# A change to a kernel

A Trainium2 kernel in raw Bass. Each change is traced through the code before it is run; then its result is given, and at the end why.

## The inputs

From the reference program:

~~~python
kernel_name = 'mk_dlrm_tower_d1_rec_r8_4ba464'
~~~

The reference program's inputs, by name, type and shape:

~~~text
r_dense_x: float32 [512, 128]
ids: int32 [512, 26]
tbl_0: float32 [125000, 128]
tbl_1: float32 [1000, 128]
tbl_2: float32 [1250, 128]
tbl_3: float32 [1250, 128]
tbl_4: float32 [1250, 128]
tbl_5: float32 [1000, 128]
tbl_6: float32 [1250, 128]
tbl_7: float32 [1000, 128]
tbl_8: float32 [1250, 128]
tbl_9: float32 [1000, 128]
tbl_10: float32 [12500, 128]
tbl_11: float32 [12500, 128]
tbl_12: float32 [1000, 128]
tbl_13: float32 [12500, 128]
tbl_14: float32 [1250, 128]
tbl_15: float32 [1250, 128]
tbl_16: float32 [12500, 128]
tbl_17: float32 [12500, 128]
tbl_18: float32 [1000, 128]
tbl_19: float32 [1250, 128]
tbl_20: float32 [12500, 128]
tbl_21: float32 [1250, 128]
tbl_22: float32 [12500, 128]
tbl_23: float32 [12500, 128]
tbl_24: float32 [1000, 128]
tbl_25: float32 [1000, 128]
W_top1: float32 [479, 512]
b_top1: float32 [512]
W_top2: float32 [512, 256]
b_top2: float32 [256]
W_top3: float32 [256, 1]
~~~

## The kernel

This version passes the check below.

~~~python
from contextlib import ExitStack
import concourse.bass as bass
from concourse import mybir
F32 = mybir.dt.float32
F16 = mybir.dt.float16
BF16 = mybir.dt.bfloat16
U32 = mybir.dt.uint32
I32 = mybir.dt.int32
I16 = mybir.dt.int16
ALU = mybir.AluOpType
ACT = mybir.ActivationFunctionType
P = 128
BATCH = 512
D = 128
TILES = BATCH // P
NTAB = 26
NVEC = NTAB + 1
SLOTS = 32
FIRST = 7
FEW = [(a, g) for g in range(FIRST) for a in range(g)]
QUAD = 4
NCOL = NVEC - FIRST
PART_COLS = NCOL // 4
BATCH_AT = [0, 48, 96, P]
BATCHES = len(BATCH_AT) - 1
SPARE = SLOTS - NVEC
FEW_PER_CHUNK = 4 * SPARE
FEW_CHUNKS = -(-len(FEW) // FEW_PER_CHUNK)
FEW_COLS = (FEW_CHUNKS - 1) * P + SLOTS
FEW_PARTS = 3
FEW_GO = len(FEW) // FEW_PARTS
ALONE = 3
assert len(FEW) == FEW_PARTS * FEW_GO and FEW_CHUNKS == 2 and len(FEW) - FEW_PER_CHUNK <= SPARE
GRAM_ROWS = SLOTS * (QUAD - 1) + NVEC
H1, H2 = 512, 256
HC1 = H1 // P
BANK = 512
WARM_UP = 8
RING = 3
HOT = [1, 5, 7, 9, 12, 18, 24]
HOT_ROWS = 1000
HOT_PARTS = 125
CHUNKS = HOT_ROWS // HOT_PARTS
PADDED_ROWS = P * CHUNKS
COLD = [f for f in range(NTAB) if f not in HOT]
GROUP_SIZES = [3, 4, 4, 4, 2, 1, 1]
LATE_HOT = 25
ROW_GROUP = 5
IDS_A_LOAD = 32
ROWS_FIRST = 64
LATE_TILE = 2
SLOT_FIELD = [NTAB] + COLD + HOT
LOOKUPS = HOT + [LATE_HOT]
assert COLD[-1] == LATE_HOT
TURNED = 1 + len(COLD)
GROUPS = [list(range(1 + sum(GROUP_SIZES[:g]), 1 + sum(GROUP_SIZES[:g + 1]))) for g in range(len(GROUP_SIZES))]
assert GROUPS[-1] == [TURNED - 1] and GROUPS[ROW_GROUP] == [TURNED - 2]
NG = len(GROUPS)
def groups_of(t):
    return NG if t < LATE_TILE else NG - 1
FEW_AFTER = 2
TURNS_AFTER = [[[1], [2, 3], [4, 5], [6]], [[1, 2], [3, 4], [5], []], [[1, 2], [3], [5], [4]]]
ORDER = [None, range(NG), range(NG - 1), [0] + [g for after in TURNS_AFTER[2] for g in after]]
EARLY_TURNS = [[], [0], [1], [2, 3], [4, 5, 6], []]
def build(nc, x, x_t, ids, row_ids, hot_ids_in, hot_tables, tables, w1_pairs, w1_dense, b1, w2, b2, w3, out):
    n_hot = len(HOT)
    n_look = len(LOOKUPS)
    assert all(t.shape[0] == PADDED_ROWS for t in hot_tables)
    with ExitStack() as ctx:
        def sb(name, shape, dt):
            return ctx.enter_context(nc.sbuf_tensor(name, shape, dt))
        def psum(name, shape, dt=F32):
            return ctx.enter_context(nc.psum_tensor(name, shape, dt))
        def sem(name):
            return ctx.enter_context(nc.semaphore(name))
        idx = sb("idx", [P, TILES, NTAB], U32)
        rows = sb("rows", [P, TILES, TURNED, D], F32)
        ident = sb("ident", [P, P], F32)
        XT = sb("XT", [P, BATCH, SLOTS], F32)
        denseT = sb("denseT", [P, BATCH], F32)
        few = sb("few", [P, TILES, FEW_COLS], F32)
        few_prod = sb("few_prod", [P, 2, D], F32)
        PAIRS = sb("PAIRS", [P, PART_COLS, BATCH], F32)
        W1P = sb("W1P", [P, PART_COLS, H1], F32)
        W1D = sb("W1D", [P, H1], F32)
        W2 = sb("W2", [P, HC1, H2], F32)
        W3 = sb("W3", [P, H2], F32)
        B1 = sb("B1", [P, HC1], F32)
        B2 = sb("B2", [P, H2], F32)
        h1 = sb("h1", [P, HC1, P], F32)
        h2 = sb("h2", [P, H2], F32)
        h2_prod = sb("h2_prod", [P, H2], F32)
        y = sb("y", [P, TILES], F32)
        hot_tab = [sb(f"hot_tab{i}", [P, CHUNKS * D], F32) for i in range(RING)]
        hot_rest = [sb(f"hot_rest{i}", [P, CHUNKS * D], F32) for i in range(2)]
        hot_low = [sb(f"hot_low{i}", [P, CHUNKS * D], BF16) for i in range(2)]
        hot_ids = sb("hot_ids", [P, n_look, BATCH], I16)
        onehot = [sb(f"onehot{i}", [P, CHUNKS, BATCH], BF16) for i in range(2)]
        first_row_i = sb("first_row_i", [P, 1], I32)
        first_row = sb("first_row", [P, 1], F32)
        turn_ps = [psum(f"turn_ps{i}", [P, BANK]) for i in range(2)]
        gram_ps = psum("gram_ps", [P, 4, BANK])
        h1_ps = psum("h1_ps", [P, HC1, P])
        h2_ps = psum("h2_ps", [P, BANK])
        idx_in = sem("idx_in")
        dense_in = sem("dense_in")
        dense_t_in = sem("dense_t_in")
        dense_placed = sem("dense_placed")
        w1_in = sem("w1_in")
        w2_in = sem("w2_in")
        bias_in = sem("bias_in")
        w3_in = sem("w3_in")
        hot_in = [sem(f"hot_in{i}") for i in range(RING)]
        ids_first_in = sem("ids_first_in")
        ids_next_in = sem("ids_next_in")
        ids_rest_in = sem("ids_rest_in")
        rows_fetched = sem("rows_fetched")
        gathered = [sem(f"gathered{g}") for g in range(NG)]
        ident_zero = sem("ident_zero")
        ident_ready = sem("ident_ready")
        iota_ready = sem("iota_ready")
        first_row_ready = sem("first_row_ready")
        padding_clear = sem("padding_clear")
        few_cleared = sem("few_cleared")
        rest_ready = sem("rest_ready")
        low_ready = sem("low_ready")
        onehot_ready = sem("onehot_ready")
        turned = sem("turned")
        turn_read = {"act": sem("turn_read_act"), "dve": sem("turn_read_dve")}
        gram_ready = sem("gram_ready")
        few_step = sem("few_step")
        pairs_zero = sem("pairs_zero")
        pairs_act = sem("pairs_act")
        pairs_dve = sem("pairs_dve")
        h1_sum = sem("h1_sum")
        h1_ready = sem("h1_ready")
        h2_sum = sem("h2_sum")
        h2_biased = sem("h2_biased")
        h1_ready_dve = sem("h1_ready_dve")
        y_ready = sem("y_ready")
        stored = sem("stored")
        block = ctx.enter_context(nc.Block())
        last_hot = ("hot", n_hot - 1, 1, TILES)
        late_hot = ("hot", n_hot, LATE_TILE, TILES)
        fills = []
        for n in range(n_hot - 1):
            fills += [("hot", n, 0, TILES)] + [("turn", 0, g) for g in EARLY_TURNS[n]]
        fills.append(("hot", n_hot - 1, 0, 1))
        n_first = len(fills)
        fills.append(("turn", 1, 0))
        for t in range(TILES):
            fills.append(("few", t))
            if t == 0:
                fills.append(last_hot)
            if t < TILES - 1:
                fills += [("turn", t + 1, g) for g in ORDER[t + 1] if t or g]
            if t == LATE_TILE - 1:
                fills.append(late_hot)
        fill_no = {item: i for i, item in enumerate(fills)}
        reader = ["act" if i < n_first or item in (last_hot, late_hot) or (item[0] == "turn" and item[2] % 2 == 0) else "dve"
                  for i, item in enumerate(fills)]
        few_bank = {t: turn_ps[fill_no[("few", t)] % 2] for t in range(TILES)}
        other_bank = turn_ps[1 - fill_no[("few", TILES - 1)] % 2]
        def fill_bank(i):
            early = [turn_ps[0][:], turn_ps[1][:], gram_ps[:, 0, :], gram_ps[:, 1, :]]
            return early[i % 4] if i < n_first else turn_ps[i % 2][:]
        def bank_before(i):
            if i < n_first:
                return i - 4
            return max([j for j in range(n_first) if j % 4 == i % 2], default=-1) if i - 2 < n_first else i - 2
        def wait_emptied(eng, upto):
            for who in ("act", "dve"):
                count = reader[:upto + 1].count(who)
                if count:
                    eng.wait_ge(turn_read[who], count)
        def fills_for_tile(t):
            return max(i for i, item in enumerate(fills)
                       if (item[2] <= t < item[3] if item[0] == "hot" else item[0] == "turn" and item[1] == t))
        def hot_done(n):
            return max(i for i, item in enumerate(fills) if item[:2] == ("hot", n)) + 1
        def gather_count(g):
            return len(GROUPS[g])
        def load_hot(eng, n):
            if n >= RING:
                eng.wait_ge(turned, hot_done(n - RING))
            eng.dma_start(hot_tab[n % RING][:], hot_tables[n].rearrange("(p c) d -> p (c d)", c=CHUNKS)) \
                .then_inc(hot_in[n % RING], 16)
        @block.sync
        def _(sp):
            def fetch_rows(lo, hi):
                s = GROUPS[ROW_GROUP][0]
                table = tables[SLOT_FIELD[s]]
                for a in range(lo, hi, IDS_A_LOAD):
                    _, picked = nc.values_load_multi_w_load_instructions(
                        row_ids[0:1, a:a + IDS_A_LOAD], engines=[mybir.EngineType.SP], min_val=0,
                        max_val=table.shape[0] - 1,
                        skip_runtime_bounds_check_because="the lookup's ids are rows of their table by definition")
                    for k, row in enumerate(picked):
                        sp.dma_start(rows[a + k:a + k + 1, TILES - 1, s, :], table[bass.ds(row, 1), :]) \
                            .then_inc(rows_fetched, 16)
            load_hot(sp, 0)
            sp.dma_start(hot_ids[:, 1:3, :], hot_ids_in[:, 1:3, :]).then_inc(ids_next_in, 16)
            load_hot(sp, 1)
            sp.dma_start(rows[:, :, 0, :], x.rearrange("(p t) d -> p t d", t=TILES)).then_inc(dense_in, 16)
            sp.dma_start(hot_ids[:, 3:n_look, :], hot_ids_in[:, 3:n_look, :]).then_inc(ids_rest_in, 16)
            sp.dma_start(denseT[:], x_t).then_inc(dense_t_in, 16)
            load_hot(sp, 2)
            fetch_rows(0, ROWS_FIRST)
            sp.dma_start(W1P[:], w1_pairs).then_inc(w1_in, 16)
            sp.dma_start(W1D[:], w1_dense).then_inc(w1_in, 16)
            sp.dma_start(B1[:], b1).then_inc(bias_in, 16)
            sp.dma_start(B2[:], b2).then_inc(w3_in, 16)
            sp.dma_start(W2[:], w2.rearrange("(c p) n -> p c n", p=P)).then_inc(w2_in, 16)
            sp.dma_start(W3[:], w3).then_inc(w3_in, 16)
            fetch_rows(ROWS_FIRST, P)
            sp.wait_ge(y_ready, TILES)
            sp.dma_start(out.rearrange("(p t) o -> p (t o)", t=TILES), y[:]).then_inc(stored, 16)
            sp.wait_ge(stored, 16)
        @block.gpsimd
        def _(pool):
            pool.wait_ge(ident_zero, 1)
            pool.affine_select(out=ident[:], in_=ident[:], compare_op=ALU.not_equal, fill=1.0, base=0,
                               pattern=[[-1, P]], channel_multiplier=1).then_inc(ident_ready, 1)
            pool.iota(first_row_i[:], pattern=[[1, 1]], base=0, channel_multiplier=-CHUNKS).then_inc(iota_ready, 1)
            nc.gpsimd.memset(few[:], 0.0).then_inc(few_cleared, 1)
            pool.wait_ge(idx_in, 16)
            for t in range(TILES):
                for g in range(groups_of(t)):
                    if t == TILES - 1 and g == ROW_GROUP:
                        continue
                    if t:
                        pool.wait_ge(gathered[g], 16 * gather_count(g) * t)
                    for s in GROUPS[g]:
                        f = SLOT_FIELD[s]
                        pool.indirect_dma_start(
                            rows[:, t, s, :], None, tables[f],
                            bass.IndirectOffsetOnAxis(ap=idx[:, t, f:f + 1], axis=0)) \
                            .then_inc(gathered[g], 16)
        def empty_bank(eng, copy, i):
            eng.wait_ge(turned, i + 1)
            ps = fill_bank(i)
            item = fills[i]
            if item[0] == "hot":
                _, n, a, b = item
                slot = TURNED + n if n < n_hot else TURNED - 1
                copy(XT[:, a * P:b * P, slot], ps[:, 0:(b - a) * P]).then_inc(turn_read[reader[i]], 1)
                return
            _, t, g = item
            s0, n = GROUPS[g][0], len(GROUPS[g])
            here = slice(t * P, (t + 1) * P)
            copy(XT[:, here, s0:s0 + n],
                 ps[:, 0:n * P].rearrange("d (f s) -> d s f", f=n)).then_inc(turn_read[reader[i]], 1)
        def h1_out(t, n):
            if t == TILES - 1:
                return [h1_ps[:, 0, :], gram_ps[:, 2, 0:P], other_bank[:, 0:P], few_bank[t][:, 0:P]][n]
            return h1_ps[:, n, :]
        def move_pairs(eng, copy, t, i, quads, done):
            eng.wait_ge(gram_ready, BATCHES * t + i + 1)
            fours = (BATCH_AT[i + 1] - BATCH_AT[i]) // (2 * QUAD)
            banks = gram_ps[:, 2 * (i % 2):2 * (i % 2) + 2, 0:fours * QUAD * NCOL]
            b0, b1 = t * P + BATCH_AT[i], t * P + BATCH_AT[i + 1]
            for j in quads:
                for s in range(4):
                    cols = slice(j * NCOL + s * PART_COLS, j * NCOL + (s + 1) * PART_COLS)
                    src = banks[32 * j:32 * j + NVEC].rearrange("a k (q n) -> a k q n", q=fours)[:, :, :, cols]
                    dst = PAIRS[32 * s:32 * s + NVEC, :, b0:b1] \
                        .rearrange("a n (k q j) -> a k q j n", q=fours, j=QUAD)[:, :, :, j, :]
                    last = copy(dst, src)
            last.then_inc(done, 1)
        @block.scalar
        def _(act):
            def copy(dst, src):
                return nc.scalar.copy(dst, src)
            def relu1(t, n):
                nc.scalar.activation(h1[:, n, :], h1_out(t, n), ACT.Relu,
                                     bias=B1[:, n:n + 1]).then_inc(h1_ready, 1)
            def zero_pairs(a, b):
                zeros = few[:, 0:1, 0:P].broadcast_to([P, b - a, P])
                for c in range(TILES):
                    cols = slice(c * P, (c + 1) * P)
                    last = nc.scalar.activation(PAIRS[:, a:b, cols], zeros, ACT.Identity)
                last.then_inc(pairs_zero, 1)
            act.dma_start(idx[:], ids).then_inc(idx_in, 16)
            act.dma_start(hot_ids[:, 0, :], hot_ids_in[:, 0, :]).then_inc(ids_first_in, 16)
            act.wait_ge(few_cleared, 1)
            zero_pairs(0, PART_COLS // 2)
            zero_pairs(PART_COLS // 2, PART_COLS)
            nc.scalar.activation(XT[:, :, NVEC:SLOTS], few[:, 0:1, 0:SPARE].broadcast_to([P, BATCH, SPARE]),
                                 ACT.Identity).then_inc(padding_clear, 1)
            act.wait_ge(dense_t_in, 16)
            copy(XT[:, :, 0], denseT[:]).then_inc(dense_placed, 1)
            for i in range(n_first):
                empty_bank(act, copy, i)
                if fills[i][0] == "hot" and RING <= fills[i][1] + RING < n_look:
                    load_hot(act, fills[i][1] + RING)
            def first_layer(t):
                if t == 0:
                    act.wait_ge(bias_in, 16)
                act.wait_ge(h1_sum, t + 1)
                for n in range(HC1):
                    relu1(t, n)
            empty_bank(act, copy, fill_no[("turn", 1, 0)])
            for t in range(TILES):
                for i in range(BATCHES):
                    move_pairs(act, copy, t, i, (0, 1), pairs_act)
                if t == 0:
                    empty_bank(act, copy, fill_no[last_hot])
                if t == TILES - 1:
                    break
                for g in range(0 if t else 2, groups_of(t + 1), 2):
                    empty_bank(act, copy, fill_no[("turn", t + 1, g)])
                if t == LATE_TILE - 1:
                    empty_bank(act, copy, fill_no[late_hot])
                first_layer(t)
            for n in (0, 2):
                act.wait_ge(h1_sum, t + n + 1)
                relu1(t, n)
        @block.vector
        def _(dve):
            def copy(dst, src):
                return nc.vector.tensor_copy(dst, src)
            def few_pairs(t, part):
                if part == 0:
                    dve.wait_ge(few_cleared, 1)
                    if t == 0:
                        dve.wait_ge(pairs_zero, 2)
                    dve.wait_ge(dense_in, 16)
                for g in range(NG):
                    if GROUPS[g][0] < FIRST:
                        dve.wait_ge(gathered[g], 16 * gather_count(g) * (t + 1))
                for i in range(part * FEW_GO, (part + 1) * FEW_GO):
                    a, g = FEW[i]
                    step = len(FEW) * t + i
                    if step and step % ALONE == 0:
                        dve.wait_ge(few_step, step)
                    elif step >= 2:
                        dve.wait_ge(few_step, step - 1)
                    col = few_place(i)[1] * P + few_place(i)[0]
                    nc.vector.tensor_tensor_reduce(
                        out=few_prod[:, step % 2, :], in0=rows[:, t, a, :], in1=rows[:, t, g, :], scale=1.0,
                        scalar=0.0, op0=ALU.mult, op1=ALU.add,
                        accum_out=few[:, t, col:col + 1]).then_inc(few_step, 1)
            def add_few(t):
                here = slice(t * P, (t + 1) * P)
                dve.wait_ge(pairs_act, BATCHES * (t + 1))
                dve.wait_ge(pairs_dve, BATCHES * (t + 1))
                dve.wait_ge(turned, fill_no[("few", t)] + 1)
                nc.vector.tensor_tensor(PAIRS[:, 0, here], PAIRS[:, 0, here], few_bank[t][:, 0:P], ALU.add)
                nc.vector.tensor_tensor(PAIRS[0:SLOTS, 1, here], PAIRS[0:SLOTS, 1, here],
                                        few_bank[t][0:SLOTS, P:2 * P], ALU.add).then_inc(turn_read["dve"], 1)
            def relu_dve(t, n):
                dve.wait_ge(h1_sum, t + n + 1)
                nc.vector.tensor_scalar(h1[:, n, :], h1_out(t, n), B1[:, n:n + 1], 0.0,
                                        ALU.add, ALU.max).then_inc(h1_ready_dve, 1)
            def finish(t):
                dve.wait_ge(h2_sum, t + 1)
                if t:
                    dve.wait_ge(y_ready, t)
                else:
                    dve.wait_ge(w3_in, 32)
                nc.vector.tensor_tensor(h2[:], h2_ps[:, 0:H2], B2[:], ALU.add).then_inc(h2_biased, 1)
                dve.wait_ge(h2_biased, t + 1)
                nc.vector.scalar_tensor_tensor(h2_prod[:], h2[:], 0.0, W3[:], ALU.max, ALU.mult,
                                               accum_out=y[:, t:t + 1]).then_inc(y_ready, 1)
            nc.vector.memset(ident[:], 0.0).then_inc(ident_zero, 1)
            dve.wait_ge(iota_ready, 1)
            copy(first_row[:], first_row_i[:]).then_inc(first_row_ready, 1)
            def prepare_table(n, samples):
                b = n % 2
                part = slice(0, HOT_PARTS)
                tab = hot_tab[n % RING][part, :]
                if n >= 2:
                    dve.wait_ge(turned, hot_done(n - 2))
                dve.wait_ge([ids_first_in, ids_next_in, ids_next_in, ids_rest_in][min(n, 3)], 16)
                for k in range(CHUNKS):
                    nc.vector.tensor_scalar(onehot[b][part, k, samples], hot_ids[part, n, samples],
                                            first_row[part, 0:1], float(k),
                                            ALU.add, ALU.is_equal).then_inc(onehot_ready, 1)
                dve.wait_ge(hot_in[n % RING], 16 * (n // RING + 1))
                high = tab.bitcast(BF16)[:, 1::2]
                nc.vector.tensor_tensor(hot_rest[b][part, :], tab, high, ALU.subtract).then_inc(rest_ready, 1)
                dve.wait_ge(rest_ready, n + 1)
                mid = hot_rest[b][part, :].bitcast(BF16)[:, 1::2]
                nc.vector.tensor_tensor(hot_low[b][part, :], hot_rest[b][part, :], mid,
                                        ALU.subtract).then_inc(low_ready, 1)
            dve.wait_ge(first_row_ready, 1)
            for n in range(n_hot):
                prepare_table(n, slice(0, BATCH))
            for part in range(FEW_PARTS):
                few_pairs(0, part)
            for t in range(TILES):
                for i in range(BATCHES):
                    move_pairs(dve, copy, t, i, (2, 3), pairs_dve)
                add_few(t)
                if t:
                    finish(t - 1)
                if t == TILES - 1:
                    break
                for part in range(FEW_PARTS):
                    few_pairs(t + 1, part)
                    empty_bank(dve, copy, fill_no[("turn", t + 1, 2 * part + 1)])
                if t == LATE_TILE - 2:
                    prepare_table(n_hot, slice(LATE_TILE * P, BATCH))
            dve.wait_ge(bias_in, 16)
            relu_dve(t, 1)
            relu_dve(t, 3)
            finish(t)
        @block.tensor
        def _(pe):
            pe.wait_ge(ident_ready, 1)
            for _ in range(WARM_UP):
                nc.tensor.matmul(h2_ps[:, 0:P], ident[:], ident[:], start=True, stop=True)
            def bank_free(i):
                if bank_before(i) >= 0:
                    wait_emptied(pe, bank_before(i))
            def fill(item):
                i = fill_no[item]
                ps = fill_bank(i)
                bank_free(i)
                if item[0] == "hot":
                    _, n, lo, hi = item
                    b = n % 2
                    ps = ps[:, 0:(hi - lo) * P]
                    part = slice(0, HOT_PARTS)
                    words = [hot_tab[n % RING][part, :].bitcast(BF16), hot_rest[b][part, :].bitcast(BF16)]
                    pe.wait_ge(hot_in[n % RING], 16 * (n // RING + 1))
                    for which in range(3):
                        if which == 1:
                            pe.wait_ge(rest_ready, n + 1)
                        if which == 2:
                            pe.wait_ge(low_ready, n + 1)
                        for k in range(CHUNKS):
                            if which == 0:
                                pe.wait_ge(onehot_ready, CHUNKS * n + k + 1)
                            if which < 2:
                                w = words[which][:, 2 * k * D + 1:2 * (k + 1) * D:2]
                            else:
                                w = hot_low[b][part, k * D:(k + 1) * D]
                            last = nc.tensor.matmul(ps, w, onehot[b][part, k, lo * P:hi * P],
                                                    start=(which == 0 and k == 0), stop=(which == 2 and k == CHUNKS - 1))
                    last.then_inc(turned, 1)
                    return
                _, t, g = item
                if t == TILES - 1 and g == ROW_GROUP:
                    pe.wait_ge(rows_fetched, 16 * P)
                else:
                    pe.wait_ge(gathered[g], 16 * gather_count(g) * (t + 1))
                for k, s in enumerate(GROUPS[g]):
                    last = nc.tensor.transpose(ps[:, k * P:(k + 1) * P], rows[:, t, s, :], ident[:])
                last.then_inc(turned, 1)
            def turn_few(t):
                i = fill_no[("few", t)]
                bank_free(i)
                pe.wait_ge(few_step, len(FEW) * (t + 1))
                nc.tensor.transpose(few_bank[t][:, 0:P], few[:, t, 0:P], ident[:])
                nc.tensor.transpose(few_bank[t][0:SLOTS, P:2 * P], few[:, t, P:FEW_COLS], ident[:]).then_inc(turned, 1)
            def gram(t, i):
                if i == 0:
                    wait_emptied(pe, max(n_first - 1, fills_for_tile(t)))
                b = BATCHES * t + i
                if b >= 2:
                    pe.wait_ge(pairs_act, b - 1)
                    pe.wait_ge(pairs_dve, b - 1)
                fours = (BATCH_AT[i + 1] - BATCH_AT[i]) // (2 * QUAD)
                for q in range(2 * fours):
                    s0 = t * P + BATCH_AT[i] + q * QUAD
                    four = XT[:, s0:s0 + QUAD, :]
                    o = (q % fours) * QUAD * NCOL
                    last = nc.tensor.matmul(gram_ps[0:GRAM_ROWS, 2 * (i % 2) + q // fours, o:o + QUAD * NCOL],
                                            four.rearrange("d s f -> d (s f)")[:, 0:GRAM_ROWS], four[:, :, FIRST:NVEC],
                                            start=True, stop=True)
                last.then_inc(gram_ready, 1)
            def layer1_dense(t, n):
                nc.tensor.matmul(h1_out(t, n), W1D[:, n * P:(n + 1) * P], denseT[:, t * P:(t + 1) * P],
                                 start=True, stop=False)
            def layer1_pairs(t, n):
                order = list(range(FEW_CHUNKS, PART_COLS)) + list(range(FEW_CHUNKS))
                for k in order:
                    if n == 0 and k == order[0]:
                        pe.wait_ge(pairs_act, BATCHES * (t + 1))
                        pe.wait_ge(pairs_dve, BATCHES * (t + 1))
                    if n == 0 and k == 0:
                        wait_emptied(pe, fill_no[("few", t)])
                    last = nc.tensor.matmul(h1_out(t, n), W1P[:, k, n * P:(n + 1) * P], PAIRS[:, k, t * P:(t + 1) * P],
                                            start=False, stop=(k == order[-1]))
                if t == TILES - 1 or n == HC1 - 1:
                    last.then_inc(h1_sum, 1)
            def layer2(t):
                if t:
                    pe.wait_ge(y_ready, t)
                for k in range(HC1):
                    if t == TILES - 1 and k % 2:
                        pe.wait_ge(h1_ready_dve, k // 2 + 1)
                    else:
                        pe.wait_ge(h1_ready, HC1 * t + (k // 2 if t == TILES - 1 else k) + 1)
                    last = nc.tensor.matmul(h2_ps[:, 0:H2], h1[:, k, :], W2[:, k, :], start=(k == 0), stop=(k == HC1 - 1))
                last.then_inc(h2_sum, 1)
            for item in fills[:n_first]:
                fill(item)
            fill(("turn", 1, 0))
            pe.wait_ge(padding_clear, 1)
            pe.wait_ge(dense_placed, 1)
            for t in range(TILES):
                if t:
                    turn_few(t)
                for i in range(BATCHES):
                    gram(t, i)
                    if t == 0 and i == FEW_AFTER:
                        turn_few(t)
                if t == 0:
                    fill(last_hot)
                    pe.wait_ge(w1_in, 32)
                else:
                    if t == 1:
                        pe.wait_ge(w2_in, 16)
                    layer2(t - 1)
                if t == TILES - 1:
                    break
                if t:
                    fill(("turn", t + 1, 0))
                    pe.wait_ge(h1_ready, HC1 * t)
                for n in range(HC1):
                    layer1_dense(t, n)
                    layer1_pairs(t, n)
                    for g in TURNS_AFTER[t][n]:
                        fill(("turn", t + 1, g))
                    if t == LATE_TILE - 1 and n == HC1 - 2:
                        fill(late_hot)
            pe.wait_ge(pairs_act, BATCHES * (t + 1) - 1)
            pe.wait_ge(pairs_dve, BATCHES * (t + 1) - 1)
            for n in range(HC1 - 1):
                layer1_dense(t, n)
            for n in range(HC1):
                if n == HC1 - 1:
                    layer1_dense(t, n)
                layer1_pairs(t, n)
            layer2(t)
def few_place(i):
    chunk, i = divmod(i, FEW_PER_CHUNK)
    quadrant, row = divmod(i, SPARE)
    return SLOTS * quadrant + NVEC + row, chunk
def pair_rows():
    rows = []
    slot = {f: s for s, f in enumerate(SLOT_FIELD)}
    n = 0
    for i in range(NVEC):
        for j in range(i + 1, NVEC):
            a, g = sorted((slot[i], slot[j]))
            if g < FIRST:
                rows.append((*few_place(FEW.index((a, g))), n))
            else:
                s, k = divmod(g - FIRST, PART_COLS)
                rows.append((32 * s + a, k, n))
            n += 1
    return rows, n
def kernel(**inputs):
    import numpy as _np
    import concourse.bacc as _bacc
    from concourse import mybir as _mybir
    from concourse.bass_utils import run_bass_kernel_spmd as _run
    nc = _bacc.Bacc("TRN2", target_bir_lowering=False, num_devices=1)
    arrays, args = {}, {}
    def give(name, a):
        a = _np.ascontiguousarray(a)
        arrays[f"in_{name}_dram"] = a
        args[name] = nc.dram_tensor(f"in_{name}_dram", a.shape, _mybir.dt.from_np(a.dtype), kind="ExternalInput").ap()
        return args[name]
    x = give("r_dense_x", inputs["r_dense_x"])
    x_t = give("x_t", _np.asarray(inputs["r_dense_x"]).reshape(P, TILES, D).transpose(2, 1, 0).reshape(D, BATCH))
    by_tile = _np.asarray(inputs["ids"]).reshape(P, TILES, NTAB)
    ids = give("ids", by_tile.view(_np.uint32))
    hot_ids = _np.ascontiguousarray(by_tile.transpose(2, 1, 0)[LOOKUPS]).view(_np.int16)[..., ::2].reshape(len(LOOKUPS), BATCH)
    row_ids = give("row_ids", by_tile[:, TILES - 1, SLOT_FIELD[GROUPS[ROW_GROUP][0]]].reshape(1, P))
    hot_ids = give("hot_ids", _np.broadcast_to(hot_ids, (P, *hot_ids.shape)))
    tables = [give(f"tbl_{f}", inputs[f"tbl_{f}"]) for f in range(NTAB)]
    fill_up = _np.zeros((PADDED_ROWS - HOT_ROWS, D), _np.float32)
    hot_tables = [give(f"hot_{f}", _np.concatenate([_np.asarray(inputs[f"tbl_{f}"]), fill_up])) for f in LOOKUPS]
    w1 = _np.asarray(inputs["W_top1"])
    where, n_pairs = pair_rows()
    p, k, r = (_np.array(c) for c in zip(*where))
    w1_pairs = _np.zeros((P, PART_COLS, H1), w1.dtype)
    w1_pairs[p, k] = w1[r]
    w1p = give("w1_pairs", w1_pairs)
    w1d = give("w1_dense", w1[n_pairs:])
    b1 = give("b_top1", _np.asarray(inputs["b_top1"]).reshape(HC1, P).T)
    w2 = give("W_top2", inputs["W_top2"])
    b2 = give("b_top2", _np.broadcast_to(_np.asarray(inputs["b_top2"]), (P, H2)))
    w3 = give("W_top3", _np.broadcast_to(_np.asarray(inputs["W_top3"]).reshape(H2), (P, H2)))
    out = nc.dram_tensor("out_0_dram", (BATCH, 1), _mybir.dt.float32, kind="ExternalOutput").ap()
    build(nc, x, x_t, ids, row_ids, hot_ids, hot_tables, tables, w1p, w1d, b1, w2, b2, w3, out)
    r = _run(nc, [arrays], core_ids=[0])
    return r.results[0]["out_0_dram"]
~~~

## The check

Each version is built for the chip and then run in the instruction-level simulator with its race detector on. The run must end, and the outputs must be finite and agree with the reference within bounds. A version can fail by a data race, a semaphore race, a deadlock, NaN or inf, wrong values, a read of memory that it has not written, or a refusal by the build. The simulator fills memory that was never written with NaN and refuses most reads of bytes that still belong to an earlier tile.

## Change 1, to the kernel above

~~~diff
--- before.py
+++ after.py
@@ -41,6 +41,7 @@
 HOT_ROWS = 1000
 HOT_PARTS = 125
 CHUNKS = HOT_ROWS // HOT_PARTS
+HALF_COLS = CHUNKS * D // 2
 PADDED_ROWS = P * CHUNKS
 COLD = [f for f in range(NTAB) if f not in HOT]
 GROUP_SIZES = [3, 4, 4, 4, 2, 1, 1]
@@ -59,9 +60,9 @@
 def groups_of(t):
     return NG if t < LATE_TILE else NG - 1
 FEW_AFTER = 2
-TURNS_AFTER = [[[1], [2, 3], [4, 5], [6]], [[1, 2], [3, 4], [5], []], [[1, 2], [3], [5], [4]]]
+TURNS_AFTER = [[[1], [2, 3], [4, 5], [6]], [[1, 2], [3, 4], [5], []], [[1, 2], [5], [3], [4]]]
 ORDER = [None, range(NG), range(NG - 1), [0] + [g for after in TURNS_AFTER[2] for g in after]]
-EARLY_TURNS = [[], [0], [1], [2, 3], [4, 5, 6], []]
+EARLY_TURNS = [[], [0], [1], [2, 3], [4, 5], [6]]
 def build(nc, x, x_t, ids, row_ids, hot_ids_in, hot_tables, tables, w1_pairs, w1_dense, b1, w2, b2, w3, out):
     n_hot = len(HOT)
     n_look = len(LOOKUPS)
@@ -110,6 +111,7 @@
         w2_in = sem("w2_in")
         bias_in = sem("bias_in")
         w3_in = sem("w3_in")
+        hot_half_in = sem("hot_half_in")
         hot_in = [sem(f"hot_in{i}") for i in range(RING)]
         ids_first_in = sem("ids_first_in")
         ids_next_in = sem("ids_next_in")
@@ -180,6 +182,17 @@
             return max(i for i, item in enumerate(fills) if item[:2] == ("hot", n)) + 1
         def gather_count(g):
             return len(GROUPS[g])
+        def half_of(half):
+            if half is None:
+                return range(CHUNKS), slice(0, 2 * HALF_COLS)
+            return range(half * CHUNKS // 2, (half + 1) * CHUNKS // 2), slice(half * HALF_COLS, (half + 1) * HALF_COLS)
+        def words_done(n, half):
+            return 1 if half == 0 else n + 2
+        def wait_table(eng, n, half):
+            if half == 0:
+                eng.wait_ge(hot_half_in, 16)
+            else:
+                eng.wait_ge(hot_in[n % RING], 16 * (n // RING + 1))
         def load_hot(eng, n):
             if n >= RING:
                 eng.wait_ge(turned, hot_done(n - RING))
@@ -198,7 +211,11 @@
                     for k, row in enumerate(picked):
                         sp.dma_start(rows[a + k:a + k + 1, TILES - 1, s, :], table[bass.ds(row, 1), :]) \
                             .then_inc(rows_fetched, 16)
-            load_hot(sp, 0)
+            sp.dma_start(idx[:], ids).then_inc(idx_in, 16)
+            for half in range(2):
+                cols = slice(half * HALF_COLS, (half + 1) * HALF_COLS)
+                sp.dma_start(hot_tab[0][:, cols], hot_tables[0].rearrange("(p c) d -> p (c d)", c=CHUNKS)[:, cols]) \
+                    .then_inc(hot_half_in if half == 0 else hot_in[0], 16)
             sp.dma_start(hot_ids[:, 1:3, :], hot_ids_in[:, 1:3, :]).then_inc(ids_next_in, 16)
             load_hot(sp, 1)
             sp.dma_start(rows[:, :, 0, :], x.rearrange("(p t) d -> p t d", t=TILES)).then_inc(dense_in, 16)
@@ -280,7 +297,6 @@
                     cols = slice(c * P, (c + 1) * P)
                     last = nc.scalar.activation(PAIRS[:, a:b, cols], zeros, ACT.Identity)
                 last.then_inc(pairs_zero, 1)
-            act.dma_start(idx[:], ids).then_inc(idx_in, 16)
             act.dma_start(hot_ids[:, 0, :], hot_ids_in[:, 0, :]).then_inc(ids_first_in, 16)
             act.wait_ge(few_cleared, 1)
             zero_pairs(0, PART_COLS // 2)
@@ -368,21 +384,26 @@
             def prepare_table(n, samples):
                 b = n % 2
                 part = slice(0, HOT_PARTS)
-                tab = hot_tab[n % RING][part, :]
                 if n >= 2:
                     dve.wait_ge(turned, hot_done(n - 2))
                 dve.wait_ge([ids_first_in, ids_next_in, ids_next_in, ids_rest_in][min(n, 3)], 16)
-                for k in range(CHUNKS):
+                for half in ([0, 1] if n == 0 else [None]):
+                    prepare_part(n, samples, half)
+            def prepare_part(n, samples, half):
+                b = n % 2
+                part = slice(0, HOT_PARTS)
+                chunks, cols = half_of(half)
+                for k in chunks:
                     nc.vector.tensor_scalar(onehot[b][part, k, samples], hot_ids[part, n, samples],
                                             first_row[part, 0:1], float(k),
                                             ALU.add, ALU.is_equal).then_inc(onehot_ready, 1)
-                dve.wait_ge(hot_in[n % RING], 16 * (n // RING + 1))
+                wait_table(dve, n, half)
+                tab, rest = hot_tab[n % RING][part, cols], hot_rest[b][part, cols]
                 high = tab.bitcast(BF16)[:, 1::2]
-                nc.vector.tensor_tensor(hot_rest[b][part, :], tab, high, ALU.subtract).then_inc(rest_ready, 1)
-                dve.wait_ge(rest_ready, n + 1)
-                mid = hot_rest[b][part, :].bitcast(BF16)[:, 1::2]
-                nc.vector.tensor_tensor(hot_low[b][part, :], hot_rest[b][part, :], mid,
-                                        ALU.subtract).then_inc(low_ready, 1)
+                nc.vector.tensor_tensor(rest, tab, high, ALU.subtract).then_inc(rest_ready, 1)
+                dve.wait_ge(rest_ready, words_done(n, half))
+                mid = rest.bitcast(BF16)[:, 1::2]
+                nc.vector.tensor_tensor(hot_low[b][part, cols], rest, mid, ALU.subtract).then_inc(low_ready, 1)
             dve.wait_ge(first_row_ready, 1)
             for n in range(n_hot):
                 prepare_table(n, slice(0, BATCH))
@@ -423,13 +444,15 @@
                     ps = ps[:, 0:(hi - lo) * P]
                     part = slice(0, HOT_PARTS)
                     words = [hot_tab[n % RING][part, :].bitcast(BF16), hot_rest[b][part, :].bitcast(BF16)]
-                    pe.wait_ge(hot_in[n % RING], 16 * (n // RING + 1))
-                    for which in range(3):
+                    passes = [(half, which) for half in ([0, 1] if n == 0 else [None]) for which in range(3)]
+                    for half, which in passes:
+                        if which == 0:
+                            wait_table(pe, n, half)
                         if which == 1:
-                            pe.wait_ge(rest_ready, n + 1)
+                            pe.wait_ge(rest_ready, words_done(n, half))
                         if which == 2:
-                            pe.wait_ge(low_ready, n + 1)
-                        for k in range(CHUNKS):
+                            pe.wait_ge(low_ready, words_done(n, half))
+                        for k in half_of(half)[0]:
                             if which == 0:
                                 pe.wait_ge(onehot_ready, CHUNKS * n + k + 1)
                             if which < 2:
@@ -501,16 +524,16 @@
             pe.wait_ge(padding_clear, 1)
             pe.wait_ge(dense_placed, 1)
             for t in range(TILES):
-                if t:
-                    turn_few(t)
+                if t == TILES - 1:
+                    layer2(t - 1)
                 for i in range(BATCHES):
                     gram(t, i)
-                    if t == 0 and i == FEW_AFTER:
+                    if i == FEW_AFTER:
                         turn_few(t)
                 if t == 0:
                     fill(last_hot)
                     pe.wait_ge(w1_in, 32)
-                else:
+                elif t < TILES - 1:
                     if t == 1:
                         pe.wait_ge(w2_in, 16)
                     layer2(t - 1)
~~~

### Trace

1. The hunks in order:
 - `HALF_COLS` is new: 8*128//2 = 512 columns.
 - `TURNS_AFTER[2]` becomes `[[1, 2], [5], [3], [4]]`, so `ORDER[3]` becomes 0,1,2,5,3,4. `EARLY_TURNS` moves turn (0,6) behind hot 5. Both touch `fills`, the banks of `turn_ps`, `turned` and `turn_read`.
 - The semaphore `hot_half_in` and the helpers `half_of`, `words_done` and `wait_table` are new.
 - SP issues the `idx` load and loads table 0 in two halves; the `idx` load leaves ACT's queue.
 - `prepare_table` calls `prepare_part`, per half for n=0; `rest_ready` and `low_ready` gain one count each.
 - PE's hot fill runs six passes for n=0.
 - `turn_few(t)` follows gram 2 on every tile; for t=3 `layer2(2)` precedes the grams.

2. The `idx` load. SP issues it with `.then_inc(idx_in, 16)`, and the only consumer is still `pool.wait_ge(idx_in, 16)`. ACT's remaining first DMA signals `ids_first_in`. The load keeps one issuer and its own semaphore, so this closes.

3. Table 0 in halves. Half 0 writes `hot_tab[0][:, 0:512]` and signals `hot_half_in`; half 1 writes columns 512 to 1023 and signals `hot_in[0]`. Can one completion stand for the other? No: each half has a semaphore, and the full 16 is awaited, which the Trainium skill's DMA page requires. For n=3, `hot_in[0]` must reach 16*(1+1)=32: half 1 plus one whole load, which is correct. That later load waits on `hot_done(0)`, and PE's matmuls behind that count waited for both halves and for DVE's `rest_ready` and `low_ready`. No overwrite comes early.

4. DVE and PE counts for table 0.
 - DVE issues onehot chunks 0..3, rest (1), low (1), chunks 4..7, rest (2), low (2). `words_done(0,0)`=1 and `words_done(0,1)`=2. Table 1 makes 3 = n+2, and table 7 makes 9.
 - PE waits `onehot_ready` k+1 in the same order: 1..4, then 5..8.
 - `start` holds only for which=0, k=0, in half 0; `stop` only for which=2, k=7, in half 1. Half 1's k=4 accumulates.
 - PE reads hot_low columns k*128, inside the finished half.
 - The new operands have 125 partitions and contiguous 512-column slices; the bf16 view is every second of 1024 halves, again 512 elements. SBUF is legal for VectorE.
 Nothing fails here.

5. `EARLY_TURNS`. The fills before `n_first` are now: hot0; hot1, g0; hot2, g1; hot3, g2, g3; hot4, g4, g5; hot5, g6; hot6 first part. The count is 1+2+2+3+3+2+1=14, as before. PE and ACT both walk `fills[:n_first]`, and banks come from indices modulo 4. ACT is the only reader in this range, in fill order, so its cumulative count is exact. Turn (0,6) waits on `gathered[6]`, which Pool issues without waiting on PE. No cycle forms.

6. The indices after 14 are:
 - 14 turn(1,0), 15 few0, 16 last_hot, 17..22 turn(1,1..6), 23 few1;
 - 24..29 turn(2,0..5), 30 late_hot, 31 few2;
 - 32 turn(3,0), 33 turn(3,1), 34 turn(3,2), 35 turn(3,5), 36 turn(3,3), 37 turn(3,4), 38 few3.
 PE emits tile 3 as 0, then 1,2 after n=0, 5 after n=1, 3 after n=2, 4 after n=3. That agrees with the list, so `turned` numbering is right.

7. The emptying side. Does the reader order also follow the new list? ACT empties even groups 0,2,4 = fills 32,34,37, in increasing order. DVE's unchanged line is `empty_bank(dve, copy, fill_no[("turn", t + 1, 2 * part + 1)])`, which takes groups 1,3,5 = fills 33, 36, 35. The list has 35 before 36, but DVE reads 36 first.

8. Does a cumulative wait depend on that order? `wait_emptied` uses `reader[:upto + 1].count(who)`.
 - Fill 36 needs fill 34: the dve count through 34 is few0, three of turn 1, few1, three of turn 2, few2, turn(3,1) = 10. This is met correctly, and ACT's count covers 34.
 - Fill 37 has `bank_before(37)`=35, both in `turn_ps[1]`. The dve count through 35 is 11. DVE's 11th increment is the copy of fill 36; the copy of fill 35 is the 12th.
 So PE's wait passes once turn(3,3) has been copied, while turn(3,5) may still sit unread in `turn_ps[1]`.

9. Does another edge close it? PE between fills 36 and 37 runs layer1 with n=3, whose dense and pair matmuls wait for nothing from DVE after tile 2's pairs and few2. Fill 37 then waits on `gathered[4]`, a DMA count. DVE, after copying fill 36, runs `few_pairs(3, 2)`, seven reductions with `few_step` waits, and only then copies `ps[:, 0:P]` of fill 35; its `turned >= 36` is already met. Fill 37 has two slots and writes columns 0..255 of that bank. The write and the read overlap in bytes with nothing ordering the PE write after the DVE read. The Trainium skill's PSUM page also calls a PE write beside a VectorE read of one bank and quadrant a collision.

10. Would it hang first? PE's fill 36 depends on ACT's fill 34 and DVE's fill 33; DVE's wait for 36 depends on PE's fill 36, which does not need 35 emptied. Fill 37 needs count 11, reachable. Few3 (38) needs the dve count through 36, 12, reached after the late copy. No cycle. All `turn_read["dve"]` increments come from DVE itself in queue order, so that semaphore has no competing producers.

11. The moved PE blocks.
 - `layer2(2)` before tile 3's grams needs `y_ready` 2, given by finish(1) during DVE's tile 2, and `h1_ready` up to 12, given by ACT's first_layer(2) before its tile 3 moves. Both are reachable.
 - `turn_few(t)` after gram 2 still precedes the tile's next turns, as in `fills`; DVE finishes `few_pairs(t)` before `move_pairs(t)`, and `add_few` waits for `turned`.
 - The last tile's use of `gram_ps[:, 2]` still waits for pair counts of 11, and `other_bank` follows the wait in gram(3,0).
 These close.

12. Weighing. The halved table, the idx move and the moved layer2 and few turns hold. The certain fault is the count for fill 37: fill 5 was moved ahead of 3 in PE's order, but DVE still empties 3 before 5, so count 11 names the wrong copy. On every schedule the PE write into `turn_ps[1]` and the DVE read of turn(3,5) have no ordering edge. If PE wins, slot 18 of tile 3 gets wrong finite values, but the detector should report the unordered pair first. The forecast is a data race.

Verdict before the run: it fails with a data race (chance of passing: 4 in 100).

### Result

The version failed with a data race.

~~~text
PsumBankConflict: PSUM bank conflict (core 0): DVE READ(turn_ps1) and the earlier PE WRITE(turn_ps1) both use PSUM bank 1, partitions 0-31, and nothing orders them: the earlier instruction is PE instruction #480 and engine DVE is only synchronized with PE instructions through #472.
Prior Instruction I-2639 :  PE Matmult out=[dt.float32@turn_ps1_set+128:[[512, 128], [1, 128]]] in=[dt.float32@ident_set:[[128, 128], [1, 128]], dt.float32@rows_set+9856:[[10240, 128], [1, 128]]] start_tensor_calc=True stop_tensor_calc=True is_transpose=True tile_size=(128, 128) tile_position=(0, 0)  update:S[turned]++1
Current Instruction I-1877 : DVE TensorCopy wait:S[turned]>=36 out=[dt.float32@XT_set+12306:[[16384, 128], [32, 128]]] in=[dt.float32@turn_ps1_set:[[512, 128], [1, 128]]]  update:S[turn_read_dve]++1
~~~

## Trying a fix

Steps 7 to 9 found it: PE #480 writes `rows_set+9856`, slot 17 of tile 3 (fill 37), at `turn_ps1_set+128`, while DVE reads fill 35 (`turned>=36`) into `XT_set+12306`, slot 18. DVE must empty odd groups in `ORDER` order; ACT's even groups already agree.

~~~diff
--- before.py
+++ after.py
@@ -420,5 +420,6 @@
                 for part in range(FEW_PARTS):
                     few_pairs(t + 1, part)
-                    empty_bank(dve, copy, fill_no[("turn", t + 1, 2 * part + 1)])
+                    odd = [g for g in ORDER[t + 1] if g % 2]
+                    empty_bank(dve, copy, fill_no[("turn", t + 1, odd[part])])
                 if t == LATE_TILE - 2:
                     prepare_table(n_hot, slice(LATE_TILE * P, BATCH))
~~~

DVE now empties fills 33, 35, 36, so count 11 names the copy of fill 35 and fill 37 cannot overwrite it; tiles 1 and 2 keep 1, 3, 5. DVE now waits earlier for turn(3,5), hence for `rows_fetched`, whose SP loads wait on nothing from DVE, so no cycle appears. A second fault hidden in the moved few turns or `layer2(2)` remains the main risk; their recounted waits close, so passing is very likely. Chance of passing: 93 in 100.

The patched version passed the check.

The run confirms that, with DVE's copies in `ORDER` order, no check fires; the patched version was not run on a chip. The patch cures the fault, keeps all of change 1 and adds no wait. The forecast's "DVE now waits earlier for turn(3,5)" is false: the copy moves earlier, but that place already awaited fill 36 (`turned` 37), which PE issues after fill 35 and its `rows_fetched` wait. ACT's line needs no mending.

## Why change 1 failed

The deciding rule comes from the code: a cumulative count covers the copy of a bank's previous fill only if that copy is among the reader's first that many copies, and emptying the banks in fill order ensures this. Before the change the list 1, 2, 3, 5, 4 put turn(3,3) ahead of turn(3,5), which matched DVE's order.

On a chip (not run) the race could overwrite slot 18, and the PSUM page says a same-bank, same-quadrant TensorE write beside a VectorE read raises `PSUM_COLLISION`.

The trace in hindsight. Steps 7 to 9 decided it: DVE's emptying order against the new list, count 11 through fill 35, and bank reuse by fill 37. Recounted, they hold. The message reports the pair of step 9, through the second transpose of fill 37. The patched version keeps the halved table, the moved `idx` load, `layer2` and `turn_few`, and its run raised nothing against the closures of steps 2 to 6 and 11.

To carry over. When a change reorders fills whose reuse is guarded by a cumulative per-reader count, walk each reader's own emptying order against the new list and check that the awaited count cannot be reached before the copy of that bank's previous fill is done.
